# A change to a kernel

A Trainium2 kernel in raw Bass. Each change is traced through the code before it is run; then its result is given, and at the end why.

## The inputs

From the reference program:

~~~python
kernel_name = 'mk_decoder_preln_d2_seqx_r8_4beb38'
~~~

The reference program's inputs, by name, type and shape:

~~~text
x: float32 [4, 256, 256]
ctx_512: float32 [4, 1601, 64]
L0_attn_Wk: float32 [256, 256]
L0_attn_Wv: float32 [256, 256]
L0_attn_Wr: float32 [256, 256]
L0_attn_Wo: float32 [256, 256]
L0_attn_time_decay: float32 [16, 16]
L0_attn_time_first: float32 [16, 16]
L0_xattn_Wq: float32 [2048, 256]
L0_xattn_w_kc_q: float32 [16, 128, 192]
L0_xattn_w_kc_kv: float32 [16, 128, 64]
L0_xattn_W_qr: float32 [16, 192, 64]
L0_xattn_W_kr: float32 [16, 64, 64]
L0_xattn_Wo: float32 [256, 2048]
L0_ffn_gate_weight: float32 [8, 256]
L0_ffn_w1: float32 [8, 256, 256]
L0_ffn_w2: float32 [8, 256, 256]
L1_attn_w_qkv: float32 [3072, 256]
L1_attn_w_o: float32 [256, 2048]
L1_attn_qn_g: float32 [128]
L1_attn_qn_b: float32 [128]
L1_attn_kn_g: float32 [128]
L1_attn_kn_b: float32 [128]
L1_xattn_Wq: float32 [256, 256]
L1_xattn_Wkv_expand: float32 [512, 64]
L1_xattn_Wout: float32 [256, 256]
L1_ffn_router_w: float32 [16, 256]
L1_ffn_router_bias: float32 [16]
L1_ffn_Wu: float32 [16, 256, 128]
L1_ffn_Wg: float32 [16, 256, 128]
L1_ffn_Wd: float32 [16, 128, 256]
L1_ffn_Su: float32 [1, 256, 256]
L1_ffn_Sg: float32 [1, 256, 256]
L1_ffn_Sd: float32 [1, 256, 256]
~~~

## The kernel

This version passes the check below. Parts that the changes do not touch are left out, as marked.

~~~python
from contextlib import ExitStack
import numpy as np
import concourse.bass as bass
from concourse import mybir
P = 128
F32 = mybir.dt.float32
F32R = mybir.dt.float32r
BF16 = mybir.dt.bfloat16
U32 = mybir.dt.uint32
IndirectOffsetOnAxis = bass.IndirectOffsetOnAxis
ALU = mybir.AluOpType
ACT = mybir.ActivationFunctionType
AX = mybir.AxisListType.X
LN_EPS = 1e-5
B, T, C = 4, 256, 256
NT = B * T // P
KC = C // P
HALF = 512
L = 1601
LT = (L + P - 1) // P
LREST = L - (LT - 1) * P
D = 64
H = 16
PAIRS = H // 2
# ... lines 25 to 34 left out
class PsumBanks:
    def __init__(self, psum, filled, emptied):
        self.psum, self.filled_sem, self.emptied_sem = psum, filled, emptied
        self.jobs, self.order, self.count = {}, [], {e: 0 for e in emptied}
        self.taken = {e: 0 for e in emptied}
        self.base, self.first = 0, 0
    def start_at(self, bank):
        self.base, self.first = len(self.order), bank
    def claim(self, key, by):
        assert key not in self.jobs, key
        self.count[by] += 1
        self.jobs[key] = (len(self.order), by, self.count[by], (self.first + len(self.order) - self.base) % 8,
                          self.order[-8] if len(self.order) - self.base >= 8 else None)
        self.order.append(key)
        return self.bank(key)
    def bank(self, key):
        n = self.jobs[key][3]
        return self.psum[:, n * 512:(n + 1) * 512]
    def earlier(self, key):
        return self.jobs[key][4]
    def filled(self, key):
        return self.filled_sem, self.jobs[key][0] + 1
    def emptied(self, key):
        by, n = self.jobs[key][1:3]
        return self.emptied_sem[by], n
    def take(self, key, by):
        self.taken[by] += 1
        assert self.jobs[key][1:3] == (by, self.taken[by]), (key, self.jobs[key], self.taken)
        return self.bank(key)
def decoder(nc, x, ctx_512, L0_attn_Wk, L0_attn_Wv, L0_attn_Wr, L0_attn_Wo, L0_attn_time_decay, L0_attn_time_first,
# ... lines 65 to 69 left out
    with ExitStack() as ctx:
# ... lines 71 to 76 left out
        ident = sb("ident", [P, P])
# ... lines 78 to 92 left out
        PS = ctx.enter_context(nc.psum_tensor("PS", [P, 8 * 512], F32))
# ... lines 94 to 109 left out
        DUP = at("DUP", 192768, [P, LT, 2 * D])
# ... lines 111 to 132 left out
        KH = [at("KH0", 65536, [P, L + 1], F32R), at("KH1", 78400, [P, L + 1], F32R)]
        KL = [at("KL0", 71968, [P, L + 1], F32R), at("KL1", 145152, [P, L + 1], F32R)]
# ... lines 135 to 254 left out
        filled = sem("bank_filled")
        emptied = {"act": sem("bank_emptied_by_act"), "dve": sem("bank_emptied_by_dve"),
                   "act_turned": sem("turned_bank_emptied_by_act"),
                   "dve_shared": sem("shared_bank_emptied_by_dve")}
        banks = PsumBanks(PS, filled, emptied)
# ... lines 260 to 269 left out
        q_moved = [sem("query_low_parts_moved_even"), sem("query_low_parts_moved_odd")]
# ... lines 271 to 280 left out
        w1_split = sem("folded_query_weights_split")
# ... lines 282 to 303 left out
        phase_ended = sem("phase_ended")
# ... lines 305 to 321 left out
        q_high = sem("query_high_parts")
        dup_ready = sem("kv_duplicated")
        kt_full = sem("keys_turned")
        kh_ready = sem("key_high_parts")
        kl_ready = sem("key_low_parts")
        rows_set = sem("key_pads_set")
# ... lines 328 to 334 left out
        qm_ready = sem("maximum_rows_ready")
# ... lines 336 to 338 left out
        ctx_read = sem("context_moved_out")
        acc_step = sem("weights_added_by_pool")
        sum_full = sem("weight_sums_filled")
        norm_done = sem("context_normalised")
# ... lines 343 to 358 left out
        UNITS = B * PAIRS
# ... lines 360 to 362 left out
        FRONT, BACK = range(0, 6), range(6, LT)
        CTX_BANK = PS[:, 7 * 512:8 * 512]
        def keys_due(u):
            b, p = divmod(u, PAIRS)
            return (b + 1, p // 2) if p % 2 == 0 and b < B - 1 else None
        AHEAD = 4
# ... lines 369 to 375 stand in the diff
            ST_ITEMS += [("block", LT * u + lt) for lt in BACK]
            ST_ITEMS += [("maxima", u + 1)] if u + 1 < UNITS else []
            ST_ITEMS += [("keys", *keys_due(u))] if keys_due(u) else []
            ST_ITEMS += [("sums", u - 1)] if u else []
        ST_ITEMS += [("sums", UNITS - 1)]
        ST_AT = {item: n for n, item in enumerate(ST_ITEMS)}
# ... lines 382 to 384 left out
        def plain_banks(n):
# ... lines 386 to 392 stand in the diff
        NEXT0 = [range(GROUP0[e] + 1 if e else 0, GROUP0[min(e + 1, E0 - 1)] + 1) for e in range(E0)]
# ... lines 394 to 401 left out
        def ended(eng, n):
            eng.drain().then_inc(phase_ended, 1)
            eng.wait_ge(phase_ended, 4 * n)
        @block.tensor
        def _(pe):
            def begin(key, by):
                ps = banks.claim(key, by)
                if banks.earlier(key) is not None:
                    pe.wait_ge(*banks.emptied(banks.earlier(key)))
                return ps
            def mm(o, a, b, start=True, stop=True, **kw):
                return nc.tensor.matmul(o, a, b, start=start, stop=stop, **kw)
            def turn(key, by, parts):
                ps = begin(key, by)
                c = 0
                for a in parts:
                    r, w = a.shape
                    last = nc.tensor.transpose(ps[0:w, c:c + r], a, ident[0:r, 0:r])
# ... lines 420 to 497 left out
            for p in range(PAIRS):
                ps = begin(("w2", p), "act")
                for c, (whole, rest) in enumerate(((0, P), (QW // 2, 32))):
                    o = 256 * c
                    nc.tensor.transpose(ps[:, o:o + P], W2E[:, p, whole:whole + P], ident[:, :])
                    for s in range(2):
                        rows = slice(s * D, (s + 1) * D)
                        last = mm(ps[rows, o + P + s * D:o + P + (s + 1) * D], W2E[rows, p, rest:rest + D], ident[rows, rows])
                last.then_inc(filled, 1)
            turn_x(1)
            ended(pe, 1)
            def z_jobs(n):
                p, half = n // 2, n % 2
                pe.wait_ge(w1_split, p + 1)
                for j in range(3):
                    ps = begin(("z", p, half, j), "dve")
# ... lines 514 to 516 left out
            def q_job(n):
                p, half, s = n // 2, n % 2, n % 2
                pe.wait_ge(*banks.emptied(("z", p, half, 2)))
                ps = begin(("q", p, half), "dve")
                for c, r in enumerate((zc, zs)):
                    mm(ps[0:64, :], W2[:, p, c, 0:64], r[:, s, 0, :], c == 0, False, skip_group_check=True)
                    mm(ps[64:128, :], W2[:, p, c, 64:128], r[:, s, 1, :], c == 0, False, skip_group_check=True)
# ... lines 524 to 536 stand in the diff
                    pe.wait_ge(*st_freed(n - 3))
                return st_bank(*item)
            def keys(b, q):
                pe.wait_ge(dup_ready, 2 * (b + 1))
                ps = st_begin("keys", b, q)
                for i, lt in enumerate(range(4 * q, min(4 * q + 4, LT))):
                    w = P if lt < LT - 1 else LREST
                    last = nc.tensor.transpose(ps[:, i * P:i * P + w], DUP[0:w, lt, :], ident[0:w, 0:w])
                last.then_inc(kt_full, 1)
            def plain_scores(n):
# ... lines 547 to 559 stand in the diff
                              KH[b % 2][h * D:(h + 1) * D, k0:k0 + HALF])
# ... lines 561 to 569 stand in the diff
                        last = mm(ps[:, a:a + 66], QALL[:, p, b, h, st * P:(st + 1) * P], KH[b % 2][:, 3 * HALF:3 * HALF + 66])
                last.then_inc(tail_full, 1)
            def turn_maxima(u):
                pe.wait_ge(mx_ready, u + 1)
                ps = st_begin("maxima", u)
                nc.tensor.transpose(ps[0:4, 0:P], nm[u % 2][:, :], ident[:, :]).then_inc(mt_full, 1)
            def turned_scores(u, blocks):
                b, p = divmod(u, PAIRS)
                if blocks is FRONT:
                    pe.wait_ge(qh_moved[u % 2], 32 * (u // 2 + 1))
                    pe.wait_ge(qm_ready, u + 1)
                for lt in blocks:
                    w = P if lt < LT - 1 else LREST + 1
                    ps = st_begin("block", LT * u + lt)[0:w, :]
                    mm(ps, KH[b % 2][:, lt * P:lt * P + w], QALL[:, p, b, :, :], True, False)
                    mm(ps, KL[b % 2][0:68, lt * P:lt * P + w], QM[u % 2][0:68, :], False, True).then_inc(st_full, 1)
            def context(u, blocks):
                b = u // PAIRS
                if u >= 1:
                    pe.wait_ge(ctx_read, u)
                for lt in blocks:
                    c, j = divmod(lt, 2)
                    w = P if lt < LT - 1 else LREST
                    pe.wait_ge(p_ready, LT * u + lt + 1)
                    for h in range(2):
                        last = mm(CTX_BANK[h * D:(h + 1) * D, 0:T], KVR[0:w, b, lt, :],
                                  PW[c][0:w, j * HALF + h * T:j * HALF + (h + 1) * T], lt == 0, lt == LT - 1)
                    if j == 1 or lt == LT - 1:
                        last.then_inc(ctx_part, 1)
            def weight_sums(u):
                pe.wait_ge(acc_step, ADDS * (u + 1))
                ps = st_begin("sums", u)
# ... lines 602 to 609 stand in the diff
            turn_maxima(0)
            for n in range(PLAINS, PLAINS + AHEAD):
                plain_scores(n)
            for u in range(UNITS):
                middle, late, after = plains_after(u)
                turned_scores(u, FRONT)
                if u + 1 < UNITS:
# ... lines 617 to 622 left out
                if u + 1 < UNITS:
                    turn_maxima(u + 1)
                if keys_due(u):
                    keys(*keys_due(u))
                if u >= 1:
                    weight_sums(u - 1)
                context(u, range(LT))
                for n in after:
                    plain_scores(n)
            pe.drain().then_inc(phase_ended, 1)
            banks.start_at(3)
            def attended(t):
                if t == 0:
# ... lines 636 to 642 stand in the diff
                for kc in range(KC):
                    turn(("ht", 2, g, kc), "act" if g or kc else "dve",
                         [HN[2][:, 4 * g + i, kc * P:(kc + 1) * P] for i in range(4)])
            def logits0(g):
                for kc in range(KC):
                    pe.wait_ge(*banks.emptied(("ht", 2, g, kc)))
                ps = begin(("logits0", g), "dve")
# ... lines 650 to 654 left out
            def rank0():
                pe.wait_ge(mask_ready, NT - 1)
                ps = begin("rank0", "dve")
# ... lines 658 to 663 left out
            def up0(e):
# ... lines 665 to 667 left out
                ps = begin(("u0", e), "act")
# ... lines 669 to 673 left out
            def down0(e):
                pe.wait_ge(*banks.emptied(("u0", e)))
                ps = begin(("d0", e), "dve")
# ... lines 677 to 688 left out
            weight_sums(UNITS - 1)
# ... lines 690 to 707 left out
            for e in range(E0 + 1):
# ... lines 709 to 711 left out
                    up0(e)
# ... lines 713 to 719 stand in the diff
                for kc in range(KC):
# ... lines 721 to 725 left out
            for n in range(6 * NT):
                qkv(n)
                t, g = n // 6, n % 6
                if g < 5 and 5 * t + g >= 4:
# ... lines 730 to 736 stand in the diff
                        score(k, units[k])
# ... lines 738 to 752 left out
            def a_score(n, unit):
                b, g, st = unit
                tok = slice((2 * b + st) * P, (2 * b + st + 1) * P)
                nk = P * (st + 1)
                for i in range(st + 1):
                    ps = begin(("a", "s", n, i), "act")
# ... lines 759 to 765 left out
            def a_use(n, unit):
                b, g, st = unit
                ps = begin(("a", "o", n), "dve")
# ... lines 769 to 771 left out
            def latents():
# ... lines 773 to 777 left out
                for ct in range(KC):
                    for g in range(2):
                        pe.wait_ge(*banks.emptied(("ylat", g)))
                        ps = begin(("yk", ct, g), "act")
                        mm(ps, y_kvT[:, ct * P:(ct + 1) * P], y_latT[:, 2 * g:2 * g + 2, :]).then_inc(filled, 1)
                for b in range(B):
                    ps = begin(("yv", b), "act")
# ... lines 785 to 789 left out
            for t in range(NT):
                if t == 4:
                    latents()
                if t % 2 == 0:
# ... lines 794 to 800 stand in the diff
            def y_score(n, unit):
                b, ct, hg, st = unit
                tok = slice((2 * b + st) * P, (2 * b + st + 1) * P)
# ... lines 804 to 806 left out
                both = [begin(("y", "s", n, i), "act") for i in range(2)]
                for ps in both:
                    mask(ps, st, 2)
                for i, ps in enumerate(both):
                    rows = slice(32 * (2 * hg + i), 32 * (2 * hg + i + 1))
# ... lines 812 to 814 left out
            def y_use(n, unit):
                b, ct, hg, st = unit
                ps = begin(("y", "o", n), "dve")
# ... lines 818 to 879 left out
            def tile_down(j):
                pe.wait_ge(*banks.emptied(("eh", j)))
                ps = begin(("ey", j), "act")
# ... lines 883 to 910 left out
                    tile_down(j - 2)
# ... lines 912 to 918 stand in the diff
            def link(ins):
                steps[0] += 1
                ins.then_inc(act_step, 1)
                act.wait_ge(act_step, steps[0])
            def copy_out(key, dst, src=None):
                ps = banks.take(key, "act")
                act.wait_ge(*banks.filled(key))
                nc.scalar.activation(dst, src(ps) if src else ps, ACT.Copy).then_inc(emptied["act"], 1)
# ... lines 927 to 957 left out
            for ct in range(KC):
                for half in range(2):
                    cols = slice(half * HALF, (half + 1) * HALF)
# ... lines 961 to 963 left out
                    nc.scalar.activation(first, first, ACT.Copy, scale=r_tf[:, ct:ct + 1]).then_inc(w_exp, 1)
                if ct == 0:
                    guarded(0)
            for ct in range(KC):
                for half in range(2):
                    cols = slice(half * HALF, (half + 1) * HALF)
                    ps = banks.take(("kvr", 2, ct, half), "act")
                    act.wait_ge(*banks.filled(("kvr", 2, ct, half)))
                    nc.scalar.activation(r_sig[:, ct, cols], ps, ACT.Sigmoid).then_inc(emptied["act"], 1)
# ... lines 973 to 982 left out
            for g in range(4):
                ps = banks.take(("w2t", g), "act")
                act.wait_ge(*banks.filled(("w2t", g)))
                src = ps[:, 0:2 * QW].rearrange("p (i q) -> p i q", i=2)
                nc.scalar.activation(W2E[:, 2 * g:2 * g + 2, 0:QW], src, ACT.Copy)
                nc.scalar.activation(W2E[:, 2 * g:2 * g + 2, QW:QW + 32], src[:, :, 0:32], ACT.Copy).then_inc(emptied["act"], 1)
            for g in range(4):
                copy_out(("u", g), U[:, 2 * g:2 * g + 2, :])
            def folded(pairs):
                for p in pairs:
                    ps = banks.take(("w2", p), "act")
                    act.wait_ge(*banks.filled(("w2", p)))
                    src = ps.rearrange("p (c w) -> p c w", c=2)
                    nc.scalar.activation(W2[:, p, :, 0:P], src[:, :, 0:P], ACT.Copy)
                    nc.scalar.activation(W2[0:D, p, :, P:P + D], src[0:D, :, P:P + D], ACT.Copy)
                    nc.scalar.activation(W2[D:P, p, :, P + D:256], src[D:P, :, P + D:256], ACT.Copy).then_inc(emptied["act"], 1)
# ... lines 999 to 1002 left out
            folded(range(4, PAIRS))
            for g in range(2):
                for kc in range(KC):
                    act.wait_ge(*banks.filled(("ht", 1, g, kc)))
                    nc.scalar.activation(z_HTh[:, g, kc, :], banks.bank(("ht", 1, g, kc)), ACT.Copy).then_inc(x_high1, 1)
# ... lines 1008 to 1021 stand in the diff
                for lt in blocks:
                    c, j = divmod(lt, 2)
# ... lines 1024 to 1026 left out
                    rows = P if c < 6 else LREST
                    act.wait_ge(st_full, LT * u + lt + 1)
                    nc.scalar.activation(PW[c][0:rows, j * HALF:(j + 1) * HALF], st_bank("block", LT * u + lt)[0:rows, :],
                                         ACT.Exp).then_inc(p_ready, 1)
            def context_out(u):
# ... lines 1032 to 1039 stand in the diff
                if keys_due(u):
                    keys(*keys_due(u))
                context_out(u)
            act.drain().then_inc(phase_ended, 1)
# ... lines 1044 to 1060 left out
            for e in range(E0):
# ... lines 1062 to 1064 left out
                ps = banks.take(("u0", e), "act")
# ... lines 1066 to 1068 left out
                nc.scalar.activation(f_hT[:, e % 2, :], ps[:, 0:KC * CAP0], ACT.Gelu).then_inc(emptied["act"], 1)
# ... lines 1070 to 1076 stand in the diff
            def scaled(n):
                act.wait_ge(hinv_ready, n + 1)
                act.wait_ge(m_sum, n + 1)
                for h in range(4):
                    m1 = a_m1[:, n % 6, h * P:(h + 1) * P]
                    ins = nc.scalar.activation(m1, m1, ACT.Copy, scale=a_ss[:, n % 4, h:h + 1])
                ins.then_inc(m_scaled, 1)
            for n in range(5 * NT + 4):
                if n < 5 * NT:
# ... lines 1086 to 1089 left out
                    nc.scalar.activation(a_sq[:, n % 2, :], banks.bank(key), ACT.Square).then_inc(sq_ready, 1)
# ... lines 1091 to 1096 left out
                if n % 5 == 0 and n >= 5 and n <= 5 * NT:
# ... lines 1098 to 1104 stand in the diff
                        m = k - 3
# ... lines 1106 to 1108 left out
                        ps = banks.take(key, "act_turned")
                        act.wait_ge(*banks.filled(key))
                        nc.scalar.activation(s_pt[:, m % 2, 0, :], ps, ACT.Copy).then_inc(emptied["act_turned"], 1)
                    if k < len(units):
# ... lines 1113 to 1118 left out
                        for i in range(4 // per):
                            ps = banks.take((tag, "s", k, i), "act")
# ... lines 1121 to 1135 left out
            act.wait_ge(v_cleared, 1)
# ... lines 1137 to 1143 stand in the diff
            softmax_units("y", Y_UNITS, len(A_UNITS), 0.25)
# ... lines 1145 to 1152 left out
            for n in range(4):
                ps = banks.take(("su", n), "act")
                act.wait_ge(*banks.filled(("su", n)))
                nc.scalar.activation(e_su[:, n, :], ps, ACT.Silu).then_inc(emptied["act"], 1)
            def gate(j):
# ... lines 1158 to 1160 left out
                nc.scalar.activation(e_st[:, j % 2, :], banks.bank(("eu", j))[:, 0:P], ACT.Silu).then_inc(tile_silu, 1)
# ... lines 1162 to 1169 left out
            for j in range(TILES1 + 2):
# ... lines 1171 to 1174 left out
                if 0 <= j - 2:
# ... lines 1176 to 1182 stand in the diff
            def link(ins):
                steps[0] += 1
                ins.then_inc(dve_step, 1)
                dve.wait_ge(dve_step, steps[0])
            V = nc.vector
            def copy_out(key, dst, src=None):
                ps = banks.take(key, "dve")
                dve.wait_ge(*banks.filled(key))
                V.tensor_copy(dst, src(ps) if src else ps).then_inc(emptied["dve"], 1)
            def normalise(k, g, before=None):
# ... lines 1193 to 1205 left out
                for t in tiles:
                    V.tensor_scalar(HN[k][:, t, :], X[:, t, :], mv[:, t, 0:1], rstd[:, t:t + 1],
                                    ALU.subtract, ALU.mult).then_inc(hn_ready, 1)
# ... lines 1209 to 1224 left out
            def weighted(ct, half):
                cols = slice(half * HALF, (half + 1) * HALF)
# ... lines 1227 to 1229 left out
                V.tensor_tensor(r_wv[:, ct, cols], r_w[:, ct, cols], ps, ALU.mult).then_inc(emptied["dve"], 1)
# ... lines 1231 to 1234 left out
            for ct in range(KC):
                for half in range(2):
                    cols = slice(half * HALF, (half + 1) * HALF)
# ... lines 1238 to 1241 left out
                    V.tensor_scalar(r_w[:, ct, cols], ps, -10.0, 10.0, ALU.max, ALU.min).then_inc(emptied["dve"], 1)
# ... lines 1243 to 1254 left out
            for g in range(2):
                for kc in range(KC):
                    ps = banks.take(("ht", 1, g, kc), "dve")
                    dve.wait_ge(x_high1, KC * g + kc + 1)
                    dve.wait_ge(*banks.filled(("ht", 1, g, KC - 1)))
                    V.tensor_tensor(z_HTl[:, g, kc, :], ps, z_HTh[:, g, kc, :].bitcast(F32), ALU.subtract).then_inc(emptied["dve"], 1)
            ended(dve, 1)
            dve.wait_ge(rope_loaded, 32)
            def rotate(n):
                p, half, s = n // 2, n % 2, n % 2
                for j in range(3):
                    key = ("z", p, half, j)
                    ps = banks.take(key, "dve")
# ... lines 1268 to 1272 left out
            def lows(n):
                p, half, s = n // 2, n % 2, n % 2
                ps = banks.take(("q", p, half), "dve")
                dve.wait_ge(q_high, 2 * (n + 1))
                if n >= 2:
                    dve.wait_ge(q_moved[s], 32 * (n // 2))
                for i in range(2):
                    rows = slice(i * D, (i + 1) * D)
                    hi = QALL[rows, p, 2 * half:2 * half + 2, i, :].bitcast(F32)
                    ins = V.tensor_tensor(qlo[s][rows, :].rearrange("p (b t) -> p b t", b=2),
                                          ps[rows, :].rearrange("p (b t) -> p b t", b=2), hi, ALU.subtract)
                ins.then_inc(emptied["dve"], 1)
            rotate(0)
# ... lines 1286 to 1293 stand in the diff
                cols = slice(q * HALF, q * HALF + w)
                V.tensor_tensor(KL[b % 2][0:D, cols], st_bank("keys", b, q)[0:D, 0:w], KH[b % 2][0:D, cols].bitcast(F32),
                                ALU.subtract).then_inc(kl_ready, 1)
            def maxima(n):
# ... lines 1298 to 1303 left out
            def tail_maxima(u):
# ... lines 1305 to 1307 left out
                src = st_bank("tail", u).rearrange("p (h s c) -> p h s c", h=2, s=2)[:, :, :, 0:LREST]
# ... lines 1309 to 1316 left out
            def maximum_rows(u):
                dve.wait_ge(mt_full, u + 1)
                if u >= 2:
                    dve.wait_ge(st_full, LT * (u - 1))
                V.tensor_tensor(QM[u % 2][64:68, :].rearrange("p (j t) -> p j t", j=4),
                                st_bank("maxima", u)[0:4, 0:P].unsqueeze(1).to_broadcast([4, 4, P]),
                                ident[0:4, 0:4].unsqueeze(2).to_broadcast([4, 4, P]), ALU.mult).then_inc(qm_ready, 1)
            def normalised(u):
                b, p = divmod(u, PAIRS)
# ... lines 1326 to 1328 left out
                dve.wait_ge(inv_ready, u + 1)
# ... lines 1330 to 1337 stand in the diff
            all_maxima(0)
            maximum_rows(0)
            for n in range(PLAINS, PLAINS + AHEAD):
                maxima(n)
            for u in range(UNITS):
                middle, late, after = plains_after(u)
                if u + 1 < UNITS:
                    tail_maxima(u + 1)
                for n in middle:
                    maxima(n)
                if u + 1 < UNITS:
                    all_maxima(u + 1)
                for n in late:
                    maxima(n)
                if u + 1 < UNITS:
                    maximum_rows(u + 1)
                if keys_due(u):
                    keys(*keys_due(u))
                if u >= 1:
                    normalised(u - 1)
                for n in after:
                    maxima(n)
            dve.drain().then_inc(phase_ended, 1)
            def attended(t):
                if t == 2:
                    normalised(UNITS - 1)
# ... lines 1364 to 1387 left out
            V.tensor_tensor(f_b[:, :, 0:E0], f_l[:, :, 0:E0], bcast(f_mx[:, 0, :], E0), ALU.subtract).then_inc(e_shift, 1)
# ... lines 1389 to 1412 left out
            def centre(kc):
                for g in range(5):
                    dve.wait_ge(*banks.emptied(("awT", kc, g)))
                for h in (0, 10):
# ... lines 1417 to 1420 left out
                    link(V.tensor_tensor(qk, qk, mu.unsqueeze(2).to_broadcast([P, 10, P]), ALU.subtract))
# ... lines 1422 to 1430 left out
            for e in range(E0 + 1):
# ... lines 1432 to 1434 left out
                if e >= 1:
                    ps = banks.take(("d0", e - 1), "dve")
# ... lines 1437 to 1439 left out
                    V.tensor_copy(f_y[:, (e - 1) % 3, :], ps[0:CAP0 // 2, :]).then_inc(emptied["dve"], 1)
# ... lines 1441 to 1447 stand in the diff
                return a_m1[:, n % 6, :].rearrange("p (h d) -> p h d", h=4)
            def parts(n):
                i, s = n % 5 // 4, n // 5 % 2
                key = ("qkv", n // 5, n % 5)
                ps = banks.take(key, "dve")
# ... lines 1453 to 1470 left out
                    V.reciprocal(a_ss[:, (n - 1) % 4, :], a_ss[:, (n - 1) % 4, :]).then_inc(hinv_ready, 1)
# ... lines 1472 to 1478 stand in the diff
                        per, nk = heads_in_bank(tag, units[k]), P * (units[k][-1] + 1)
                        for i in range(4 // per):
                            key = (tag, "s", k, i)
                            dve.wait_ge(*banks.filled(key))
                            ins = V.tensor_reduce(s_mx[:, k % 3, i * per:(i + 1) * per],
                                                  banks.bank(key)[:, 0:per * nk].rearrange("p (h k) -> p h k", h=per), AX, ALU.max)
# ... lines 1485 to 1497 left out
            def a_after(n, unit):
                b, g, st = unit
# ... lines 1500 to 1506 stand in the diff
# ... lines 1507 to 1511 left out
            def hidden(n):
                half, it = divmod(n, 2)
                ps = banks.take(("sg", n), "dve_shared")
# ... lines 1515 to 1518 left out
            logits = [half_of(banks.take(("logits1", half), "dve_shared")[:, 0:NT * E1].rearrange("p (t e) -> p t e", t=NT), half)
# ... lines 1520 to 1524 left out
            first_choice(slice(0, NT), E1, f_b, e_oh[:, 0, :, :], 1)
            link(V.scalar_tensor_tensor(f_b[:, :, :], e_oh[:, 0, :, :], NEG, f_b[:, :, :], ALU.mult, ALU.add))
            first_choice(slice(0, NT), E1, f_b, e_oh[:, 1, :, :], 1)
# ... lines 1528 to 1531 left out
            for half in range(2):
                V.tensor_tensor(half_of(f_e, half), logits[half], bcast(half_of(f_mx[:, 0, :], half), E1),
                                ALU.subtract).then_inc(emptied["dve_shared"], 1)
            hidden(0)
            ps = banks.take("rank1", "dve")
# ... lines 1537 to 1578 left out
            def gated_tile(j):
                ps = banks.take(("eu", j), "dve")
# ... lines 1581 to 1597 left out
            for t in range(NT):
                dve.wait_ge(*banks.emptied(("sd", t)))
                dve.wait_ge(both_back[t], 32)
# ... lines 1601 to 1607 stand in the diff
            steps = [0]
            def link(ins):
                steps[0] += 1
                ins.then_inc(pool_step, 1)
                pool.wait_ge(pool_step, steps[0])
# ... lines 1613 to 1615 left out
            G.memset(KVR[:, :, LT - 1, :], 0.0).then_inc(kv_cleared, 1)
# ... lines 1617 to 1621 left out
            pool.drain().then_inc(decay_set, 1)
# ... lines 1623 to 1629 left out
            def split(p):
                wide, narrow = slice(0, 2 * P), slice(2 * P, 3 * P)
                src = W1[:, :, 3 * P * p:3 * P * (p + 1)].rearrange("p k (h q) -> p k h q", h=2)
                high, low = ([w[:, :, cols].rearrange("p k (h q) -> p k h q", h=2) for cols in (wide, narrow)] for w in z_w[p])
# ... lines 1634 to 1636 left out
                for i in range(2):
                    ins = G.tensor_tensor(low[i], parts[i], high[i].bitcast(F32), ALU.subtract)
                ins.then_inc(w1_split, 1)
            pool.wait_ge(*banks.emptied(("w1", H - 1)))
            split(0)
            ended(pool, 1)
# ... lines 1643 to 1648 left out
            def doubled(b):
                for s in range(2):
                    G.tensor_copy(DUP[:, :, s * D:(s + 1) * D], KVR[:, b, :, :]).then_inc(dup_ready, 1)
            pool.wait_ge(kv_loaded, 16 * (2 * B + 2))
            for p in range(1, PAIRS):
                if p == PAIRS - 1:
                    pool.wait_ge(*banks.filled(("z", 0, 1, 2)))
                split(p)
# ... lines 1657 to 1668 stand in the diff
                    if i > 0:
# ... lines 1670 to 1678 left out
                pool.wait_ge(p_ready, LT * (u + 1))
                G.tensor_tensor(WS[u % 2][0:LREST, :], WS[u % 2][0:LREST, :], PW[6][0:LREST, :], ALU.add).then_inc(acc_step, 1)
            for u in range(UNITS):
# ... lines 1682 to 1688 stand in the diff
            pool.wait_ge(*banks.emptied(("xo", NT - 1)))
            def head_tables(i, s):
# ... lines 1691 to 1699 left out
                pool.drain().then_inc(tables_ready, 1)
# ... lines 1701 to 1703 left out
            pool.drain().then_inc(slots_cleared, 1)
# ... lines 1705 to 1714 left out
                pool.wait_ge(res_sent[i], 16 * len(range(i, E0, 3)))
# ... lines 1716 to 1722 stand in the diff
            def biased(n):
# ... lines 1724 to 1727 left out
            for n in range(5 * NT + 2):
                if n < 5 * NT:
# ... lines 1730 to 1736 stand in the diff
                pool.wait_ge(si_ready, base_n + n + 1)
# ... lines 1738 to 1747 left out
            for n, unit in enumerate(A_UNITS):
# ... lines 1749 to 1755 stand in the diff
            link(G.memset(y_wop[:, :, :, :], 0.0))
# ... lines 1757 to 1765 left out
                pool.wait_ge(tile_sent[i], 16 * len(range(i, TILES1, 4)))
# ... lines 1767 to 1773 stand in the diff
            ov = out.rearrange("b (t p) c -> (b t) p c", p=P)
            sp.dma_start(ident[:, :], ident_c).then_inc(consts_loaded, 16)
# ... lines 1776 to 1801 left out
            for b in range(B):
                whole = (LT - 1) * P
                sp.dma_start(KVR[:, b, 0:LT - 1, :], ctx_512[b, 0:whole, :].rearrange("(t p) d -> p t d", p=P)).then_inc(kv_loaded, 16)
                sp.dma_start(KVR[0:LREST, b, LT - 1, :], ctx_512[b, whole:L, :]).then_inc(kv_loaded, 16)
            for n in range(2 * PAIRS):
                p, half, s = n // 2, n % 2, n % 2
                sp.wait_ge(*banks.emptied(("q", p, half)))
                for i in range(2):
                    o = slice((1 - i) * D, (2 - i) * D)
                    sp.dma_start(QALL[o, p, 2 * half:2 * half + 2, i, :].bitcast(F32),
# ... lines 1812 to 1818 stand in the diff
                    sp.wait_ge(st_full, LT * (u - 1))
# ... lines 1820 to 1826 stand in the diff
            sp.dma_start(f_w1[:, :, :, :], L0_ffn_w1.rearrange("e (k p) i -> p e k i", p=P)).then_inc(moe0_loaded, 16)
# ... lines 1828 to 1833 left out
            for i, a in enumerate((L1_attn_qn_g, L1_attn_qn_b, L1_attn_kn_g, L1_attn_kn_b)):
# ... lines 1835 to 1841 left out
            for e in range(E0):
# ... lines 1843 to 1849 stand in the diff
            sp.dma_start(y_wo[:, :, :], L1_xattn_Wout.rearrange("(o p) i -> p o i", p=P)).then_inc(lat_loaded, 16)
            sp.dma_start(y_wkv[:, :, :], L1_xattn_Wkv_expand.rearrange("(o p) i -> p o i", p=P)).then_inc(lat_loaded, 16)
# ... lines 1852 to 1858 stand in the diff
            sp.dma_start(m_wd[:, E1:E1X, :], L1_ffn_Sd[0].rearrange("(s i) c -> i s c", i=P)).then_inc(moe1_loaded, 16)
            def up_weights(a, z):
                for i, w in enumerate((L1_ffn_Wu, L1_ffn_Wg)):
# ... lines 1862 to 1870 left out
            for i, w in enumerate((L1_ffn_Su, L1_ffn_Sg)):
# ... lines 1872 to 1944 left out
~~~

## The check

Each version is built for the chip and then run in the instruction-level simulator with its race detector on. The run must end, and the outputs must be finite and agree with the reference within bounds. A version can fail by a data race, a semaphore race, a deadlock, NaN or inf, wrong values, a read of memory that it has not written, or a refusal by the build. The simulator fills memory that was never written with NaN and refuses most reads of bytes that still belong to an earlier tile.

## Change 1, to the kernel above

~~~diff
--- before.py
+++ after.py
@@ -369,7 +369,7 @@
         def plains_after(u):
             return [[n for n in range(PLAINS * (u + 1) + a, PLAINS * (u + 1) + z) if n < PLAINS * UNITS]
                     for a, z in ((4, 6), (6, 8), (8, 10))]
-        ST_ITEMS = [("keys", 0, q) for q in range(4)] + [("tail", 0), ("maxima", 0)]
+        ST_ITEMS = [("tail", 0), ("maxima", 0)]
         for u in range(UNITS):
             ST_ITEMS += [("block", LT * u + lt) for lt in FRONT]
             ST_ITEMS += [("tail", u + 1)] if u + 1 < UNITS else []
@@ -386,7 +386,7 @@
             return PS[:, (3 + 2 * (n % 2)) * 512:(5 + 2 * (n % 2)) * 512]
         def st_freed(n):
             kind, *at_ = ST_ITEMS[n]
-            return {"keys": lambda: (kl_ready, 4 * at_[0] + at_[1] + 1), "maxima": lambda: (qm_ready, at_[0] + 1),
+            return {"keys": lambda: (kl_ready, 4 * (at_[0] - 1) + at_[1] + 1), "maxima": lambda: (qm_ready, at_[0] + 1),
                     "block": lambda: (p_ready, at_[0] + 1), "tail": lambda: (tail_read, at_[0] + 1),
                     "sums": lambda: (norm_done, at_[0] + 1)}[kind]()
         GROUP0 = [((e + 1) * CAP0 - 1) // (2 * P) for e in range(E0)]
@@ -524,13 +524,24 @@
                 for c, r in enumerate((zc, zs)):
                     last = mm(ps, W2[:, p, c, 128:256], r[:, s, 2, :], False, c == 1, skip_group_check=True)
                 last.then_inc(filled, 1)
+            def first_keys():
+                pe.wait_ge(dup_ready, 2)
+                for q in range(4):
+                    ps = begin(("k", q), "dve")
+                    for i, lt in enumerate(range(4 * q, min(4 * q + 4, LT))):
+                        w = P if lt < LT - 1 else LREST
+                        last = nc.tensor.transpose(ps[:, i * P:i * P + w], DUP[0:w, lt, :], ident[0:w, 0:w])
+                    last.then_inc(filled, 1)
             wait_ht(1)
+            banks.start_at(len(banks.order) % 8 + 4)
             z_jobs(0)
             for n in range(2 * PAIRS):
                 if n + 1 < 2 * PAIRS:
                     z_jobs(n + 1)
+                if n == 2 * PAIRS - 2:
+                    first_keys()
                 q_job(n)
-            ended(pe, 2)
+            assert banks.jobs[("q", PAIRS - 1, 1)][3] == 7
             def st_begin(*item):
                 n = ST_AT[item]
                 if n >= 3:
@@ -547,13 +558,14 @@
                 u, i = divmod(n, PLAINS)
                 b, p = divmod(u, PAIRS)
                 if n == 0:
-                    pe.wait_ge(rows_set, 1)
-                    for s in range(2):
-                        pe.wait_ge(q_moved[s], 32 * PAIRS)
+                    pe.wait_ge(q_high, 2 * (2 * PAIRS - 1))
+                    pe.wait_ge(*banks.emptied(("k", 2)))
+                if n == 1:
+                    pe.wait_ge(*banks.emptied(("q", PAIRS - 1, 0)))
                 if n >= 2:
                     pe.wait_ge(nat_read, n - 1)
-                if p == 0:
-                    pe.wait_ge(kl_ready, 4 * b + i % 3 + 1)
+                if p == 0 and b > 0:
+                    pe.wait_ge(kl_ready, 4 * (b - 1) + i % 3 + 1)
                 for h in range(2):
                     st, k0 = i // 3, i % 3 * HALF
                     last = mm(plain_banks(n)[:, h * 512:(h + 1) * 512], QALL[h * D:(h + 1) * D, p, b, h, st * P:(st + 1) * P],
@@ -561,9 +573,15 @@
                 last.then_inc(nat_full, 1)
             def plain_tail(u):
                 b, p = divmod(u, PAIRS)
+                if u == 0:
+                    pe.wait_ge(*banks.emptied(("q", PAIRS - 1, 1)))
+                    pe.wait_ge(rows_set, 1)
+                    for s in range(2):
+                        pe.wait_ge(q_moved[s], 32 * PAIRS)
                 ps = st_begin("tail", u)
-                if p == 0:
-                    pe.wait_ge(kl_ready, 4 * b + 4)
+                if p == 0 and b > 0:
+                    pe.wait_ge(rows_set, 2)
+                    pe.wait_ge(kl_ready, 4 * b)
                 for h in range(2):
                     for st in range(2):
                         a = h * 256 + st * P
@@ -602,8 +620,6 @@
                 for h in range(2):
                     last = mm(ps[h * D:(h + 1) * D, 0:T], ones[:, 0:D], WS[u % 2][:, h * T:(h + 1) * T])
                 last.then_inc(sum_full, 1)
-            for q in range(4):
-                keys(0, q)
             for n in range(PLAINS):
                 plain_scores(n)
             plain_tail(0)
@@ -636,7 +652,7 @@
                     pe.wait_ge(nat_read, PLAINS * UNITS)
                 if t == 4:
                     pe.wait_ge(ctx_read, UNITS)
-                pe.wait_ge(norm_done, PAIRS * (t // 2 + 1))
+                pe.wait_ge(norm_done, PAIRS * (t // 2 + 1) if t < 5 else UNITS - 1 if t == 5 else UNITS)
                 out_product(("xo", t), [(CTX[:, p, t * P:(t + 1) * P], U[:, p, :]) for p in range(PAIRS)])
             def turn_half(g):
                 pe.wait_ge(hn_ready, NT * 2 + 4 * (g + 1))
@@ -713,7 +729,7 @@
                 if e >= 1:
                     down0(e - 1)
             turn_x(3)
-            ended(pe, 4)
+            ended(pe, 3)
             def qkv(n):
                 t, g = n // 6, n % 6
                 ps = begin(("qkv", t, g), "dve" if g < 5 else "act")
@@ -730,7 +746,7 @@
                     qk_turn(5 * t + g - 4)
             for n in range(5 * NT - 4, 5 * NT):
                 qk_turn(n)
-            ended(pe, 5)
+            ended(pe, 4)
             def softmax_units(tag, units, turnable, score, use):
                 for k in range(len(units) + 4):
                     if k < len(units):
@@ -794,7 +810,7 @@
                     pe.wait_ge(*banks.emptied(("a", "o", 4 * (t + 2) - 1)))
                 out_product(("ao", t), [(QKT[:, h, t * P:(t + 1) * P], a_woT[:, h, :]) for h in range(H)])
             turn_x(4)
-            ended(pe, 6)
+            ended(pe, 5)
             for ct in range(KC):
                 for half in range(2):
                     chan_product(4, ("yq", ct, half), "act", lambda kc: y_wqT[:, kc, ct * P:(ct + 1) * P], half)
@@ -912,7 +928,7 @@
             pe.wait_ge(*banks.emptied(("sg", 3)))
             for t in range(4, NT):
                 shared_down(t)
-            ended(pe, 7)
+            ended(pe, 6)
         @block.scalar
         def _(act):
             steps = [0]
@@ -1008,14 +1024,18 @@
             ended(act, 1)
             for n in range(2 * PAIRS):
                 p, half = n // 2, n % 2
+                if n == 2 * PAIRS - 2:
+                    for q in range(4):
+                        act.wait_ge(*banks.filled(("k", q)))
+                        w = min(HALF, L - q * HALF)
+                        nc.scalar.activation(KH[0][:, q * HALF:q * HALF + w], banks.bank(("k", q))[:, 0:w], ACT.Copy).then_inc(kh_ready, 1)
                 act.wait_ge(*banks.filled(("q", p, half)))
                 for s in range(2):
                     rows = slice(s * D, (s + 1) * D)
                     src = banks.bank(("q", p, half))[rows, :].rearrange("p (b t) -> p b t", b=2)
                     nc.scalar.activation(QALL[rows, p, 2 * half:2 * half + 2, s, :], src, ACT.Copy).then_inc(q_high, 1)
-            ended(act, 2)
             def keys(b, q):
-                act.wait_ge(kt_full, 4 * b + q + 1)
+                act.wait_ge(kt_full, 4 * (b - 1) + q + 1)
                 w = min(HALF, L - q * HALF)
                 nc.scalar.activation(KH[b % 2][:, q * HALF:q * HALF + w], st_bank("keys", b, q)[:, 0:w], ACT.Copy).then_inc(kh_ready, 1)
             def weights(u, blocks):
@@ -1032,8 +1052,6 @@
                 b, p = divmod(u, PAIRS)
                 act.wait_ge(ctx_part, CHUNKS * (u + 1))
                 nc.scalar.activation(CTX[:, p, b * T:(b + 1) * T], CTX_BANK[:, 0:T], ACT.Copy).then_inc(ctx_read, 1)
-            for q in range(4):
-                keys(0, q)
             for u in range(UNITS):
                 weights(u, FRONT)
                 weights(u, BACK)
@@ -1070,7 +1088,7 @@
             for g in range(2):
                 deviations(3, g)
             ht_out(3)
-            ended(act, 4)
+            ended(act, 3)
             def qk_out(n):
                 t, g = n // 5, n % 5
                 copy_out(("qkT", n), QKT[:, 4 * g:4 * g + 4, t * P:(t + 1) * P])
@@ -1098,7 +1116,7 @@
                     copy_out(("qkv", n // 5 - 1, 5), a_v[:, n // 5 - 1, :])
                 if n >= 4:
                     qk_out(n - 4)
-            ended(act, 5)
+            ended(act, 4)
             def softmax_units(tag, units, base_n, scale):
                 for k in range(len(units) + 3):
                     if k >= 3:
@@ -1137,7 +1155,7 @@
             for b in range(B):
                 copy_out(("yv", b), y_v[:, b, :, :, 0:16], lambda ps: ps.rearrange("p (k h d) -> p k h d", k=2, h=H))
             turned_norm(4)
-            ended(act, 6)
+            ended(act, 5)
             for ct in range(KC):
                 for half in range(2):
                     copy_out(("yq", ct, half), y_q[:, ct, half * HALF:(half + 1) * HALF])
@@ -1176,7 +1194,7 @@
                     result_out(j - 2)
             act.wait_ge(*banks.emptied(("logits1", 1)))
             nc.scalar.activation(f_e[:, :, :], f_e[:, :, :], ACT.Exp).then_inc(e_exp, 1)
-            ended(act, 7)
+            ended(act, 6)
         @block.vector
         def _(dve):
             steps = [0]
@@ -1286,8 +1304,15 @@
             for n in range(2 * PAIRS):
                 if n + 1 < 2 * PAIRS:
                     rotate(n + 1)
+                if n == 2 * PAIRS - 2:
+                    for q in range(4):
+                        ps = banks.take(("k", q), "dve")
+                        dve.wait_ge(kh_ready, q + 1)
+                        w = min(HALF, L - q * HALF)
+                        cols = slice(q * HALF, q * HALF + w)
+                        V.tensor_tensor(KL[0][0:D, cols], ps[0:D, 0:w], KH[0][0:D, cols].bitcast(F32),
+                                        ALU.subtract).then_inc(emptied["dve"], 1)
                 lows(n)
-            ended(dve, 2)
             def keys(b, q):
                 dve.wait_ge(kh_ready, 4 * b + q + 1)
                 w = min(HALF, L - q * HALF)
@@ -1330,8 +1355,6 @@
                 dve.wait_ge(ctx_read, u + 1)
                 out_ = CTX[:, p, b * T:(b + 1) * T]
                 V.tensor_tensor(out_, out_, sums, ALU.mult).then_inc(norm_done, 1)
-            for q in range(4):
-                keys(0, q)
             for n in range(PLAINS):
                 maxima(n)
             tail_maxima(0)
@@ -1441,7 +1464,7 @@
             normalise(3, 0, result)
             normalise(3, 1, result)
             ht_out(3)
-            ended(dve, 4)
+            ended(dve, 3)
             def table(a):
                 return a.unsqueeze(1).to_broadcast([P, 4, a.shape[1]])
             def m1_of(n):
@@ -1472,7 +1495,7 @@
             dve.wait_ge(masks_loaded, 16)
             V.tensor_copy(s_maskb[:, :], s_mask[:, :])
             V.tensor_copy(s_identb[:, :], ident[:, :]).then_inc(mask_set, 1)
-            ended(dve, 5)
+            ended(dve, 4)
             def softmax_units(tag, units, base_n, scale, after):
                 for k in range(len(units) + 4):
                     if k < len(units):
@@ -1500,7 +1523,7 @@
                 copy_out(("a", "o", n), QKT[:, 4 * g:4 * g + 4, (2 * b + st) * P:(2 * b + st + 1) * P])
             softmax_units("a", A_UNITS, 0, float(P) ** -0.5, a_after)
             turned_norm(4, added("ao"))
-            ended(dve, 6)
+            ended(dve, 5)
             def y_after(n, unit):
                 b, ct, hg, st = unit
                 copy_out(("y", "o", n), y_ax[ct][:, hg, (2 * b + st) * P:(2 * b + st + 1) * P], lambda ps: ps[:, 0:P])
@@ -1601,7 +1624,7 @@
                 V.scalar_tensor_tensor(X[:, t, :], e_yg[:, t, 0, :], e_w[:, 0, t:t + 1], X[:, t, :], ALU.mult, ALU.add).then_inc(both_added, 1)
                 dve.wait_ge(both_added, t + 1)
                 V.scalar_tensor_tensor(X[:, t, :], e_yg[:, t, 1, :], e_w[:, 1, t:t + 1], X[:, t, :], ALU.mult, ALU.add).then_inc(x_final, 1)
-            ended(dve, 7)
+            ended(dve, 6)
         @block.gpsimd
         def _(pool):
             G = nc.gpsimd
@@ -1657,12 +1680,16 @@
                 if p in (2, 3, 4, 5):
                     roped(p - 2)
             doubled(0)
-            ended(pool, 2)
-            for k in (*KH, *KL):
-                link(G.memset(k[:, L:L + 1].bitcast(F32), 0.0))
-            for k in KL:
-                link(G.memset(k[64:68, :].bitcast(F32), 1.0))
-            pool.drain().then_inc(rows_set, 1)
+            pool.wait_ge(w1_split, PAIRS)
+            def pads_set(i):
+                for k in (KH[i], KL[i]):
+                    link(G.memset(k[:, L:L + 1].bitcast(F32), 0.0))
+                G.memset(KL[i][64:68, :].bitcast(F32), 1.0).then_inc(rows_set, 1)
+            pads_set(0)
+            pool.wait_ge(rows_set, 1)
+            pool.wait_ge(*banks.emptied(("q", PAIRS - 1, 1)))
+            pads_set(1)
+            pool.wait_ge(rows_set, 2)
             def added_up(u):
                 for i in range(5):
                     pool.wait_ge(p_ready, LT * u + 2 * i + 4)
@@ -1682,7 +1709,7 @@
                 b, p = divmod(u, PAIRS)
                 n = (u + 1) // PAIRS + 1 if u else 1
                 if (u == 0 or p == PAIRS - 1) and n < B:
-                    pool.wait_ge(kt_full, 4 * n)
+                    pool.wait_ge(*((kt_full, 4 * (n - 1)) if n > 1 else banks.filled(("k", 3))))
                     doubled(n)
                 added_up(u)
             pool.drain().then_inc(phase_ended, 1)
@@ -1716,7 +1743,7 @@
             for t in range(NT):
                 G.indirect_dma_start(f_yg[:, t, :], None, ys0, IndirectOffsetOnAxis(ap=f_idx[:, t:t + 1], axis=0),
                                      bounds_check=last_slot, oob_is_err=False).then_inc(res_back[t], 16)
-            ended(pool, 4)
+            ended(pool, 3)
             def rotated(n):
                 pool.wait_ge(m_part, n + 1)
                 G.tensor_tensor(a_m1[:, n % 6, :], a_m1[:, n % 6, :], a_m2[:, n % 2, :], ALU.add).then_inc(m_sum, 1)
@@ -1730,7 +1757,7 @@
                     rotated(n)
                 if n >= 2:
                     biased(n - 2)
-            ended(pool, 5)
+            ended(pool, 4)
             G.memset(y_v[:, :, :, :, :], 0.0).then_inc(v_cleared, 1)
             def over_sums(n, unit, base_n):
                 nk = P * (unit[-1] + 1)
@@ -1749,7 +1776,7 @@
                 over_sums(n, unit, 0)
             pool.wait_ge(lat_loaded, 16 * (4 + B))
             masked_keys(0)
-            ended(pool, 6)
+            ended(pool, 5)
             masked_keys(1)
             for n, unit in enumerate(Y_UNITS):
                 over_sums(n, unit, len(A_UNITS))
@@ -1767,7 +1794,7 @@
             for t in range(NT):
                 for k in range(2):
                     G.indirect_dma_start(e_yg[:, t, k, :], None, ys1, IndirectOffsetOnAxis(ap=e_idx[:, k * NT + t:k * NT + t + 1], axis=0)).then_inc(both_back[t], 16)
-            ended(pool, 7)
+            ended(pool, 6)
         @block.sync
         def _(sp):
             xv = x.rearrange("b (t p) c -> (b t) p c", p=P)
@@ -1812,7 +1839,7 @@
                                  qlo[s][i * D:(i + 1) * D, :].bitcast(F32).rearrange("p (b t) -> p b t", b=2)).then_inc(q_moved[s], 16)
             for s in range(2):
                 sp.wait_ge(q_moved[s], 32 * PAIRS)
-            sp.wait_ge(phase_ended, 4 * 2)
+            sp.wait_ge(*banks.emptied(("q", PAIRS - 1, 1)))
             for u in range(UNITS):
                 b, p = divmod(u, PAIRS)
                 if u >= 2:
@@ -1820,7 +1847,7 @@
                 for h in range(2):
                     sp.dma_start(QM[u % 2][0:D, h * T:(h + 1) * T].bitcast(F32),
                                  QALL[h * D:(h + 1) * D, p, b, h, :].bitcast(F32)).then_inc(qh_moved[u % 2], 16)
-            sp.wait_ge(phase_ended, 4 * 3)
+            sp.wait_ge(phase_ended, 4 * 2)
             sp.dma_start(g_nat[:, :], L0_ffn_gate_weight).then_inc(moe0_loaded, 16)
             sp.dma_start(f_rev[:, :, :], rev_c).then_inc(moe0_loaded, 16)
             sp.dma_start(f_tri[:, :], tri_c[:, 0:P]).then_inc(moe0_loaded, 16)
@@ -1843,7 +1870,7 @@
                 sp.wait_ge(*banks.emptied(("d0", e)))
                 sp.dma_start(ys0[e * CAP0:(e + 1) * CAP0, :].rearrange("(i p) c -> p i c", i=2),
                              f_y[:, e % 3, :].rearrange("p (i c) -> p i c", i=2)).then_inc(res_sent[e % 3], 16)
-            sp.wait_ge(phase_ended, 4 * 4)
+            sp.wait_ge(phase_ended, 4 * 3)
             sp.dma_start(s_mask[:, :], mask_c).then_inc(masks_loaded, 16)
             sp.wait_ge(*banks.filled(("a", "o", len(A_UNITS) - 1)))
             sp.dma_start(y_wq[:, :, :], L1_xattn_Wq.rearrange("(o p) i -> p o i", p=P)).then_inc(lat_loaded, 16)
@@ -1852,7 +1879,7 @@
             for b in range(B):
                 sp.dma_start(y_lat[:, 2 * b:2 * b + 2, :], ctx_512[b, 0:T, :].rearrange("(t p) d -> p t d", p=P)).then_inc(lat_loaded, 16)
             sp.dma_start(y_hm[:, :], hmask_c).then_inc(lat_loaded, 16)
-            sp.wait_ge(phase_ended, 4 * 6)
+            sp.wait_ge(phase_ended, 4 * 5)
             sp.dma_start(m_rw[:, :], L1_ffn_router_w).then_inc(router_loaded, 16)
             sp.dma_start(m_rb[:, :], L1_ffn_router_bias.partition_broadcast(P)).then_inc(moe1_loaded, 16)
             sp.dma_start(m_wd[:, 0:E1, :], L1_ffn_Wd.rearrange("e i c -> i e c")).then_inc(moe1_loaded, 16)
~~~

### Trace

1. The hunks in order.
 - `ST_ITEMS` loses the four `("keys", 0, q)` entries. The keys entry of `st_freed` moves to `4 * (b - 1) + q + 1`.
 - PE gains `first_keys()` (claims `("k", q)`, DUP, `filled`), a `start_at`, and an assert. `ended(pe, 2)` goes.
 - `plain_scores` and `plain_tail` get new waits, and `keys(0, q)` is gone from PE, ACT and DVE.
 - The `norm_done` wait in `attended` changes. The `ended` numbers drop by one on all engines.
 - ACT and DVE fill KH[0] and KL[0] at n = 14, with `kt_full` rebased.
 - Pool pads go through `pads_set(i)`, and its DUP wait changes.
 - SP waits become `emptied(q,7,1)`, 4*2, 4*3 and 4*5.

2. Bank numbers. `start_at` makes `earlier` None for the first 8 claims. `ended(pe, 1)` precedes them, and ACT and DVE finish their bank reads before their own `ended(.., 1)`, so all eight banks are free. Relative indices: z_jobs(0) takes 0-2, z_jobs(n+1) takes 3+4n..5+4n, and q_n takes 6+4n up to n = 13 (58). At n = 14, z15 takes 59-61, the keys 62-65, q14 66; q15 takes 67. With first = len%8 + 4, the assert (bank 7) holds when len%8 = 0. The earlier claims are partly left out, so len is not countable here. Taking first = 4: z15 in banks 7, 0, 1; k0-k3 in 2, 3, 4, 5; q14 in 6; q15 in 7.

3. Does the claim order match the takes? Claims for "dve" run z15, k0..k3, q14, q15. DVE at n = 14 runs `rotate(15)`, four takes of `("k", q)`, then `lows(14)`; at n = 15 `lows(15)`. The counts agree, so the assert in `take` holds.

4. Can the new block deadlock? k0 waits for index 54 (q12), k1-k3 for z14, q14 for q13, and q15 for z15's first bank. DVE empties each before reaching the keys or `lows(15)`. `first_keys` needs `dup_ready` 2. Pool posts it in `doubled(0)`, after split(7), whose printed wait is `filled(("z", 0, 1, 2))`, an early PE job. ACT waits for filled k, DVE waits for kh_ready q+1, and PE needs neither before q14. The chain ends.

5. Are the plain scores ordered behind the old users of their banks? n = 0 writes banks 3 and 4 (k1, k2) and waits for emptied k2; the DVE count is cumulative and DVE waited for ACT's `kh_ready`. That wait also covers KH[0] columns 0-1535, which are k0-k2. n = 1 writes banks 5 and 6 (k3, q14) and waits for q14 emptied; `lows` waited for q_high, so ACT's read is finished too. n = 2 waits nat_read 1, whose maxima(0) comes after `lows(15)`; PE issued q15 earlier. QALL high parts for p = 0 are covered by q_high 30, and the plain read uses only rows h*D of slot h, while the SP move targets the other rows.

6. Tail and turned work. `plain_tail(0)` waits for q15 emptied, rows_set 1 and q_moved 32*8 = 256 for each s (8 jobs × 2 DMAs × 16). It reads KH[0] columns 1536-1601: 65 from k3, and the pad column from pads_set(0). KL[0] rows 64:68 come with rows_set 1 and rows 0:64 with emptied k. Banks 0-2 formerly held z15 and k0, and CTX_BANK 7 held q15; all are drained by that wait. Slot indices 0, 1, 2 therefore need no `st_freed`, and item 3 waits for tail 0.

7. Counts for b ≥ 1. The first `kl_ready` and `kt_full` increments now come from keys(1, 0). The slot wait, ACT's wait and the plain wait use 4(b-1)+...; the tail waits 4b, which is 4(b-1)+4. `kh_ready` still counts the first four, and DVE keeps 4*b+q+1: 5 for (1,0). Pool at u = 0 waits filled k3 before doubled(1); at u = 7, n = 2, it waits kt_full 4, all of b = 1. These agree.

8. Does the shift by four slots break the hand-over to the output product? There are 2 + 416 + 62 + 12 + 32 = 524 items. If `st_bank` is item modulo 3 (its line is left out, but reuse distance 3 agrees), sums 30 is item 522 in bank 0, sums 31 is item 523 in bank 1, and item 521 is a block in bank 2. After `start_at(3)`, six consecutive xo claims put t = 4 in bank 7, t = 5 in 0. The new wait UNITS-1 = 31 at t = 5 frees sums 30; block 521 was read before PE's context finished. DVE reaches 31 inside its loop and 32 in `attended(2)`, so the stronger wait adds no cycle.

9. What did `ended(.., 2)` order that is now open? SP's QM copies and Pool's pads_set(1) wait for q15 emptied, which implies PE's last zc/zs/W2 reads, ACT's last copy and DVE's last subtraction. In-flight q_moved DMAs were outside the old barrier too. DVE enters maxima after its own `lows(15)` and a PE result; ACT's exponentials follow `plain_tail`.

10. KH[0] (65536-71944) and KL[0] (71968-78376) are now written early. ACT writes after filled k, which follows all z matmuls and w1_split 8. The Trainium skill's TensorE page says matmuls complete in program order, so z operands are finished. Pool's pads wait only for w1_split 8: this suits bytes of W1, read by the splits, and the explicit wait also covers the GPSIMD page's warning about cores running apart. The placement of W1, zc, zs and the rope tables is left out. Nothing printed shows a conflict.

11. Pads against keys: the column L memset is outside columns 0..L-1, and rows 64:68 are outside 0:64. Linked memsets precede the one incrementing rows_set. For b = 1 the tail waits rows_set 2 before KL[1] is used.

12. Phase counts: 4 after the first phase, 8 after the attention drains, then 12, 16, 20, 24 for `ended` 3-6. SP's 8, 12, 20 match the former boundaries 3, 4, 6. The left-out lines could hold a stale number, but none is printed.

13. No fault follows from the printed lines. The riskiest access is the early write of KH[0]/KL[0], closed by w1_split 8 and the filled-k chain as far as addresses are visible. The bank 0 reuse at t = 5 is closed by norm_done 31. The forecast is a pass, with hidden address placement and the parity of `len(banks.order)` as the residual risk.

Verdict before the run: it passes the check (chance of passing: 83 in 100).

### Result

The version passed the check. It also gave the right result on a Trainium2 chip.

## Why change 1 passed

A near version failed with a data race:

~~~text
PsumBankConflict: PSUM bank conflict (core 0): PE WRITE(PS) and the earlier DVE READ(PS) both use PSUM bank 0, partitions 0-31, and nothing orders them: the earlier instruction is DVE instruction #575 and engine PE is only synchronized with DVE instructions through #573.
Prior Instruction I-12870 : DVE TensorTensor wait:S[context_moved_out]>=31 out=[dt.float32@CTX_123_set+6912:[[8192, 128], [1, 256]]] in=[dt.float32@CTX_123_set+6912:[[8192, 128], [1, 256]], dt.float32@PS_set:[[4096, 128], [1, 256]]] op=AluOpType.mult  update:S[context_normalised]++1
[cut]
~~~

From that version to this one:

~~~diff
--- before.py
+++ after.py
@@ -653,5 +653,5 @@
                 if t == 4:
                     pe.wait_ge(ctx_read, UNITS)
-                pe.wait_ge(norm_done, PAIRS * (t // 2 + 1))
+                pe.wait_ge(norm_done, PAIRS * (t // 2 + 1) if t < 5 else UNITS - 1 if t == 5 else UNITS)
                 out_product(("xo", t), [(CTX[:, p, t * P:(t + 1) * P], U[:, p, :]) for p in range(PAIRS)])
             def turn_half(g):
~~~

The easiest place to break is the hand-over from the attention slots to the output products. Without the four `("keys", 0, q)` entries, `ST_ITEMS` has 2 + 416 + 62 + 12 + 32 = 524 items. With slots taken modulo 3 (the `st_bank` line is left out), sums 30 is item 522 in bank 0 and sums 31 is item 523 in bank 1. With the four entries they were items 526 and 527, in banks 1 and 2.

After `banks.start_at(3)`, the sixth claim lands in bank 0, likely `("xo", 5)`. The old wait `PAIRS * (t // 2 + 1)` gives 24 there, while `normalised(30)` posts the 31st `norm_done`. The near version's message shows this reader: a DVE TensorTensor waiting for `context_moved_out` >= 31, reading PS at bank 0 and updating `context_normalised`, unordered against a PE write. The differing line gives `UNITS - 1` = 31 at t = 5 and 32 from t = 6, so the read ends first.

The rule, from the message, is that PE and DVE accesses to one bank and the same partitions must be ordered. The PSUM page of the Trainium skill gives the same rule per bank and quadrant, and says the chip raises an error instead of stalling. The near version on a chip: not run.

The trace in hindsight. The forecast was right. Step 8 decided it: it recounted 524 items, put sums 30 in bank 0, and closed that reuse with `norm_done` 31. The message confirms bank 0 and the wait of 31 for that reader. Step 13 ranked the early KH[0]/KL[0] write as riskiest, ahead of this place; that write's addresses rest partly on left-out lines. Step 8 rested on the unseen `st_bank` line and on xo claims being consecutive. Step 2 took first = 4 without the left-out claims; the build passing the assert on bank 7 settles that `len(banks.order) % 8` was 0. The pass also leaves no stale phase count that the check can see, the doubt in step 12.

To carry over. When items are removed from a list that assigns rotating PSUM banks, recount which bank the last items take, and compare the next phase's first writes to those banks with the semaphore value posted by each last reader.
